# A change to a kernel

A Trainium2 kernel in Tile for eight cores. Each change is traced through the code before it is run; then its result is given, and at the end why.

## The kernel

This version passes the check below. Parts that the changes do not touch are left out, as marked.

~~~python
import numpy as np
import ml_dtypes
import concourse.bass as bass
import concourse.tile as tile
from concourse import mybir
from concourse.masks import make_identity
BF = mybir.dt.bfloat16
F32 = mybir.dt.float32
ACT = mybir.ActivationFunctionType
ALU = mybir.AluOpType
G8 = [list(range(8))]
CORES = ("core_a", "core_b", "hbm")
def input_shard_spec():
    return {"x": (None, CORES, None, None)}
def kernel(tc, ins, outs):
    nc = tc.nc
    out = outs[0]
    PSUM = bass.MemoryType.PSUM
    bfnp = ml_dtypes.bfloat16
    rows = np.arange(128)
    mx_np = np.zeros((128, 2, 16, 16), np.float32)
    for r in range(128):
        mx_np[r, (r // 16) % 2, r % 16, :] = 1.0
    mx_np = mx_np.astype(bfnp)
    cm_np = np.zeros((128, 8), np.float32)
    cm_np[rows, rows // 16] = 1.0
    cm_np = cm_np.astype(bfnp)
    gm_np = np.zeros((128, 4), np.float32)
    gm_np[rows, rows // 32] = 1.0
    hm_np = np.zeros((8, 128, 2), np.float32)
    for r in range(8):
        hm_np[r, :, 0] = 0.0 if r % 2 == 0 else 1.0
        hm_np[r, :, 1] = 1.0 if r % 2 == 0 else 0.0
    mx_d = nc.inline_tensor(mx_np.reshape(128, 512), name="mx_c")
    cm_d = nc.inline_tensor(cm_np, name="cm_c")
    gm_d = nc.inline_tensor(gm_np, name="gm_c")
    hm_d = nc.inline_tensor(hm_np, name="hm_c")
    with (
        tc.tile_pool(name="cst", bufs=1) as cst,
        tc.tile_pool(name="wk", bufs=1) as wk,
        tc.tile_pool(name="dr", bufs=1, space=bass.MemoryType.DRAM) as dr,
    ):
        pid_act = nc.scalar.partition_id()
        pid_dve = nc.vector.partition_id()
        ident = cst.tile([128, 128], BF, name="ident")
        make_identity(nc, ident[:])
        xtok = wk.tile([128, 4, 128], BF, name="xtok")
        win = [cst.tile([128, 4, 128], BF, name=f"win{m}") for m in range(2)]
        cw = [cst.tile([128, 2, 4], BF, name=f"cw{m}") for m in range(2)]
        cb = [cst.tile([128, 2], BF, name=f"cb{m}") for m in range(2)]
        wx = [cst.tile([40, 256], BF, name=f"wx{m}") for m in range(2)]
        wdt = [cst.tile([128, 2, 8], BF, name=f"wdt{m}") for m in range(2)]
        bdt = [cst.tile([128, 256], BF, name=f"bdt{m}") for m in range(2)]
        alog = [cst.tile([128, 2, 16], BF, name=f"alog{m}") for m in range(2)]
        dsk = [cst.tile([128, 2], BF, name=f"dsk{m}") for m in range(2)]
        wout = [cst.tile([128, 256], BF, name=f"wout{m}") for m in range(2)]
        cwt = [cst.tile([128, 1152], BF, name=f"cwt{i}") for i in range(2)]
        mx = cst.tile([128, 2, 256], BF, name="mx")
        cmk = cst.tile([128, 8], BF, name="cmk")
        gm = cst.tile([128, 4], F32, name="gm")
        hm = cst.tile([128, 2], F32, name="hm")
        gb = cst.tile([128, 4], BF, name="gb")
        def W(n, m):
            return ins[f"L0_conv_{n}{m + 1}"]
        nc.sync.dma_start(out=xtok[:], in_=ins["x"][:, :, :, :].rearrange("b c (t r) w -> (c t) b (r w)", t=8))
        for m in range(2):
            nc.sync.dma_start(out=cw[m][:], in_=W("conv_w", m)[:, :].rearrange("(p k) j -> p k j", k=2))
            nc.sync.dma_start(out=win[m][:].rearrange("p (h k) c -> p h k c", h=2), in_=W("W_in", m)[:, :].rearrange("(h p k) c -> p h k c", h=2, k=2))
            nc.gpsimd.dma_start(out=alog[m][:], in_=W("A_log", m)[:, :].rearrange("(p k) n -> p k n", k=2))
        for m in range(2):
# ... lines 71 to 80 left out
        for m in range(2):
            nc.sync.dma_start(out=wout[m][:], in_=W("W_out", m)[:, :])
        par = cst.tile([128, 2, 2, 2], F32, name="par")
        aexp = cst.tile([128, 2, 32], F32, name="aexp")
        arep = cst.tile([128, 2, 2, 8, 16], BF, name="arep")
        abc = cst.tile([128, 2, 256], BF, name="abc")
        cwf = cst.tile([128, 2, 8], F32, name="cwf")
        gbf = cst.tile([128, 4], F32, name="gbf")
        onesc = cst.tile([128, 2], F32, name="onesc")
        onesE = cst.tile([128, 128], F32, name="onesE")
        one1 = cst.tile([128, 128], BF, name="one1")
        xT = wk.tile([128, 560], BF, name="xT")
        xS = wk.tile([128, 4, 128], BF, name="xS")
        xP = wk.tile([128, 4, 2, 8, 8], BF, name="xP")
        xcY = wk.tile([128, 2, 2, 4, 2, 8, 8], BF, name="xcY")
        perm = cst.tile([128, 2, 8, 8], BF, name="perm")
        wcT = cst.tile([128, 2, 2, 4, 128], BF, name="wcT")
        wzT = cst.tile([128, 2, 2, 128], BF, name="wzT")
        wxT = cst.tile([128, 2, 2, 40], BF, name="wxT")
        wxC = cst.tile([128, 2, 2, 8, 16], BF, name="wxC")
        wdtT = cst.tile([8, 2, 2, 128], BF, name="wdtT")
        wdd = cst.tile([128, 2, 2, 2, 128], BF, name="wdd")
        woT = cst.tile([128, 2, 2, 128], BF, name="woT")
        diagD = cst.tile([128, 2, 2, 128], BF, name="diagD")
        diagC = wk.tile([128, 2, 2, 4, 128], BF, name="diagC")
        sgn = cst.tile([128, 2, 1152], BF, name="sgn")
        esum = cst.tile([128, 2], F32, name="esum")
        ejk = cst.tile([128, 128], F32, name="ejk")
        cT = cst.tile([128, 2, 9, 128], BF, name="cT")
        eb = cst.tile([128, 2], F32, name="eb")
        enE = cst.tile([128, 1], F32, name="enE")
        geE = cst.tile([128, 1], F32, name="geE")
        xc = wk.tile([128, 2, 2, 512], BF, name="xc")
        zs = wk.tile([128, 2, 4, 256], BF, name="zs")
        dt = wk.tile([128, 2, 4, 256], BF, name="dt")
        uT = wk.tile([128, 2, 4, 256], BF, name="uT")
        bcT = wk.tile([128, 2, 4, 32], BF, name="bcT")
        bc2 = wk.tile([128, 2, 4, 16], F32, name="bc2")
        cbs = wk.tile([128, 2, 4], F32, name="cbs")
        dcb = wk.tile([128, 2, 4, 128], BF, name="dcb")
        bm = wk.tile([128, 2, 2, 256], BF, name="bm")
        zz = wk.tile([128, 2048], BF, name="zz")
        BM8 = {}
        BD = [dr.tile([1, 128, 2048], BF, name=f"bd{m}") for m in range(2)]
        cm = wk.tile([128, 2, 8, 4, 2, 4, 8], BF, name="cm")
        xs = wk.tile([128, 4, 128], BF, name="xs")
        st = wk.tile([128, 4, 2], F32, name="st")
        sqj = wk.tile([128, 128], F32, name="sqj")
        big = wk.tile([128, 64 + 4096 + 64], BF, name="big")
        dm = wk.tile([128, 512], BF, name="dm")
        AE = [wk.tile([128, 4, 512], BF, name=f"ae{m}") for m in range(2)]
        man = tc.manual_schedule()
        man.__enter__()
        nc.vector.memset(dm[:], 0.0)
        nc.scalar.activation(ejk[:, 0:1], dm[:, 0:1], ACT.Exp)
        nc.gpsimd.memset(xT[:, 0:48], 0.0)
        nc.gpsimd.memset(one1[:], 0.0)
        nc.gpsimd.memset(one1[0:1, :], 1.0)
        nc.vector.memset(zz[:], 0.0)
        for m in range(2):
            nc.sync.dma_start(out=cm[:, m, :, :, :, :, :].rearrange("p a b c d e -> p (a b c d e)"), in_=zz[:])
            nc.sync.dma_start(out=BD[m][0, :, :], in_=zz[:])
        nc.sync.dma_start(out=gm[:], in_=gm_d[:, :])
        for i, nm in enumerate(["gamma0", "beta0", "gamma1", "beta1"]):
            nc.sync.dma_start(out=gb[:, i : i + 1], in_=ins["L1_conv_" + nm][:].unsqueeze(1))
        scp = tc.alloc_tile_pool(name="scp", bufs=1)
        AT = {}
        DD = {}
        MODE = ["S", "P"]
        def aload(m, lb, t0=0, t1=8):
            a = scp.tile([128, 8, 512], BF, name=f"a{m}", tag=f"a{m}", bufs=3)
            AT[m, lb] = a
            nc.sync.dma_start(
                out=a[:, t0:t1, :].rearrange("p t f -> p (t f)"),
                in_=DD[m][lb, :, 2 * t0 : 2 * t1, :].rearrange("s a d -> s (a d)").unsqueeze(1).broadcast_to([8, 16, (t1 - t0) * 512]),
            )
        def amul(eng, m, lb, t0, t1):
            a = AT[m, lb][:, t0:t1, :].rearrange("p t (q d) -> p (t q) d", q=2)
            eng.tensor_tensor(a, a, abc[:, m, :].unsqueeze(1).broadcast_to([128, 2 * (t1 - t0), 256]), op=ALU.mult)
        def aexpo(m, lb, t0, t1):
            a = AT[m, lb][:, t0:t1, :]
            nc.scalar.activation(a, a, ACT.Exp)
        def bload(m, lb):
            b8 = scp.tile([128, 8, 256], BF, name=f"bm8{m}", tag=f"bm8{m}", bufs=2)
            BM8[m, lb] = b8
            nc.sync.dma_start(out=b8[:].rearrange("p t f -> p (t f)"), in_=BD[m][0, :, :])
        def bwrite(m, lb):
            bdv = BD[m][:]
            nc.sync.dma_start(
                out=bass.AP(tensor=bdv.tensor, offset=bdv.offset, ap=[[2048 + 16, 128], [1, 16]]),
                in_=bcT[:, m, lb, 0:16],
            )
        def bmask(eng, m, lb):
            eng.tensor_tensor(
                bm[:, m, :, :].rearrange("p a (s n) -> p a s n", n=16),
                bcT[:, m, lb, 0:16].unsqueeze(1).unsqueeze(1).broadcast_to([128, 2, 16, 16]),
                mx[:].rearrange("p a (s n) -> p a s n", n=16),
                op=ALU.mult,
            )
        with tc.tile_pool(name="pf", bufs=1, space=PSUM) as pf:
            def warm(n):
                wu = pf.tile([128, 512], F32, name="wu", tag="x", bufs=4)
                for _ in range(n):
                    nc.tensor.matmul(wu[:], dm[:, 0:128], dm[:], start=True, stop=True)
            def px(m, k):
                p = pf.tile([128, 512], F32, name="px", tag="x", bufs=4)
                for j in range(4):
                    nc.tensor.matmul(p[:], wcT[:, m, k, j, :], xT[:, j * 16 : j * 16 + 512], start=(j == 0), stop=(j == 3))
                nc.scalar.activation(xc[:, m, k, :], p[:], ACT.Silu, bias=par[:, m, 0, k : k + 1])
# ... lines 190 to 197 left out
            def pw(m, k):
                p = pf.tile([128, 512], F32, name="pw", tag="w", bufs=2)
# ... lines 200 to 205 left out
            def wdt_t(m):
                ptd = pf.tile([8, 2, 128], BF, name="ptd", tag="tr", bufs=2)
                for k in range(2):
                    nc.tensor.transpose(ptd[:, k, :], wdt[m][:, k, :], ident[:])
                nc.vector.tensor_copy(wdtT[:, m, :, :], ptd[:])
            def wx_t(m):
                ptx = pf.tile([128, 2, 40], BF, name="ptx", tag="tr", bufs=2)
                for k in range(2):
                    nc.tensor.transpose(ptx[:, k, :], wx[m][:, k:256:2], ident[0:40, 0:40])
                nc.vector.tensor_copy(wxT[:, m, :, :], ptx[:])
                nc.vector.tensor_copy(wxC[:, m, :, :, :], wxT[:, m, :, 24:40].unsqueeze(2).broadcast_to([128, 2, 8, 16]))
            def pdd(m):
                p = pf.tile([128, 512], F32, name="pdd", tag="w", bufs=2)
                for k in range(2):
                    nc.tensor.matmul(p[:, k * 256 : (k + 1) * 256], wx[m][0:8, k:256:2], wdtT[:, m, :, :].rearrange("r k d -> r (k d)"), start=True, stop=True)
                nc.vector.tensor_copy(wdd[:, m, :, :, :].rearrange("p a b d -> p (a b d)"), p[:])
            def a_rep(m):
                nc.gpsimd.tensor_scalar(
                    arep[:, m, :, :, :],
                    aexp[:, m, :].rearrange("p (k n) -> p k n", k=2).unsqueeze(2).broadcast_to([128, 2, 8, 16]),
                    -1.0,
                    None,
                    op0=ALU.mult,
                )
            def a_t(m):
                pta = pf.tile([128, 2, 128], BF, name="pta", tag="tr", bufs=2)
                for k in range(2):
                    nc.tensor.transpose(pta[:, k, :], arep[:, m, k, :, :].rearrange("p s n -> p (s n)"), ident[:])
                nc.vector.tensor_copy(abc[:, m, :], pta[:].rearrange("p k d -> p (k d)"))
            def wz_t(m):
                ptz = pf.tile([128, 2, 128], BF, name="ptz", tag="tr", bufs=2)
                for k in range(2):
                    nc.tensor.transpose(ptz[:, k, :], win[m][:, 2 + k, :], ident[:])
                nc.vector.tensor_copy(wzT[:, m, :, :], ptz[:])
            def pz(m, h):
                p = pf.tile([128, 2, 256], F32, name="pz", tag="x", bufs=4)
                for i in range(2):
                    lb = 2 * h + i
                    nc.tensor.matmul(p[:, i, :], xP[:, lb, :, :, :].rearrange("c q t s -> c (q t s)"), wzT[:, m, :, :].rearrange("p k d -> p (k d)"), start=(i == 0), stop=(i == 1), skip_group_check=True)
                nc.scalar.activation(zs[:, m, 2 * h : 2 * h + 2, :], p[:], ACT.Silu)
            def xproj(m):
                pb = pf.tile([128, 4, 32], F32, name="pb", tag="w", bufs=2)
# ... lines 248 to 254 left out
            def cmask(m):
                pr = pf.tile([128, 512], F32, name="pr", tag="w", bufs=2)
# ... lines 257 to 266 left out
            def xcy(m):
                for k in range(2):
                    for q in range(2):
                        nc.gpsimd.tensor_copy(
                            xcY[:, m, k, :, q, :, :],
                            xc[:, m, k, :].rearrange("c (a t q s) -> c a t q s", a=4, t=8, q=2)[:, :, :, q, :],
                        )
            def pdt(m, h):
                p = pf.tile([128, 2, 256], F32, name="pdt", tag="x", bufs=4)
# ... lines 276 to 300 left out
            def umul(m, h, pf=pf, nb=2):
                ptc = pf.tile([128, 2, 2, 128], BF, name="ptc", tag="tr", bufs=nb)
# ... lines 303 to 312 left out
            def wo_t(m, pf, nb):
                pto = pf.tile([128, 2, 128], BF, name="pto", tag="tr", bufs=nb)
                for k in range(2):
                    nc.tensor.transpose(pto[:, k, :], wout[m][:, k:256:2], ident[:])
                nc.scalar.activation(woT[:, m, :, :], pto[:], ACT.Copy)
            def early(m, t, pool=pf, tag="x", nb=4):
                pfd = pool.tile([128, 2, 256], F32, name="pfd", tag=tag, bufs=nb)
# ... lines 320 to 335 left out
            for m in range(2):
                DD[m] = dr.tile([4, 8, 16, 256], BF, name=f"dd{m}")
# ... lines 338 to 341 left out
            pxt = pf.tile([128, 4, 128], BF, name="pxt", tag="tr", bufs=2)
# ... lines 343 to 414 left out
        with tc.tile_pool(name="ps", bufs=1, space=PSUM) as ps, tc.tile_pool(name="sc", bufs=1) as sc:
            H = {}
            Y = {}
            BT = {}
# ... lines 419 to 430 left out
            def bstep(m, l):
                if l > 31 or (MODE[m] == "P" and l > 30):
                    return
                h = ps.tile([128, 512], F32, name=f"h{m}", tag=f"h{m}", bufs=2)
                if MODE[m] == "P":
                    H[m, l] = h[:]
                    bmat(m, l, h, l == 0)
                else:
                    bmat(m, l, h, True)
                    bt = sc.tile([128, 512], BF, name=f"b{m}", tag=f"b{m}", bufs=8)
                    H[m, l] = bt[:]
                    nc.scalar.activation(bt[:], h[:], ACT.Copy)
            def av(m, l):
                lb, t = l // 8, l % 8
                return AE[m][:, t, :] if l < 4 else AT[m, lb][:, t, :]
            def mstep(m, l):
                a = av(m, l)
                nc.vector.tensor_tensor(a, a, H[m, l - 1], op=ALU.mult)
                if l < 31 and MODE[m] == "P":
                    nc.tensor.matmul(H[m, l], ident[:], a, start=False, stop=True, skip_group_check=True)
            def hstep(m, l):
                if MODE[m] == "S":
                    nc.vector.tensor_tensor(H[m, l], av(m, l), H[m, l], op=ALU.add)
# ... lines 454 to 472 left out
            def yinit(lb):
                y = ps.tile([128, 2, 256], F32, name="y", tag="y", bufs=2)
# ... lines 475 to 480 left out
            YGS = {}
            def op_gate(lb):
                yg = sc.tile([128, 4, 128], BF, name="yg", tag="yg", bufs=2)
                YGS[lb] = yg
                nc.vector.tensor_tensor(yg[:].rearrange("p (m k) d -> p m (k d)", m=2), Y[lb][:], zs[:, :, lb, :], op=ALU.mult)
            def op_trans(lb):
                pyt = ps.tile([128, 4, 128], BF, name="pyt", tag="tr", bufs=1)
                for i in range(4):
                    nc.tensor.transpose(pyt[:, i, :], YGS[lb][:, i, :], ident[:])
                ygT = sc.tile([128, 4, 128], BF, name="ygT", tag="ygT", bufs=2)
                nc.scalar.activation(
                    ygT[:].rearrange("p i (q s t) -> p (i q) t s", q=2, t=8),
                    pyt[:].rearrange("p i (q t s) -> p (i q) t s", q=2, t=8),
                    ACT.Copy,
                )
                YGS[lb] = ygT
            def op_out(lb):
                po = ps.tile([128, 128], F32, name="po", tag="o", bufs=1)
                nc.tensor.matmul(po[:], xS[:, lb, :], ident[:], start=True, stop=False)
                for i in range(4):
                    nc.tensor.matmul(po[:], YGS[lb][:, i, :], woT[:, i // 2, i % 2, :], start=False, stop=(i == 3))
                nc.scalar.activation(xs[:, lb, :], po[:], ACT.Copy, accum_out=st[:, lb, 0:1])
                incs.append(
                    cc.remote_dma_broadcast_einops(
                        big[lb::4, 64:4160].rearrange("p (b t f) -> p b t f", b=4, t=8),
                        xs[:, lb, :],
                        remote_sem=cc.sems[0],
                        repeat="R (g b t) f -> S (R g) b t f",
                        sizes={"b": 4, "t": 8},
                    )
                )
                nc.scalar.activation(sqj[:], po[:], ACT.Square, accum_out=st[:, lb, 1:2])
            def unit(U):
                r = U % 8
                return r % 2, 1 + U // 8, (r // 2) * 2, (r // 2) * 2 + 2
            def cv_sgn(i, h):
                if h == 0:
                    nc.vector.tensor_scalar(sgn[:, i, :], cwt[i][:], 3.0e38, 1.0, op0=ALU.mult, op1=ALU.min)
                else:
                    nc.vector.tensor_scalar(sgn[:, i, :], sgn[:, i, :], -1.0, None, op0=ALU.max)
            def cv_trans(i, g):
                sv_ = sgn[:, i, :].rearrange("o (i a) -> o a i", a=9)
                pcw = ps.tile([128, 3, 128], BF, name="pcw", tag="tr", bufs=1)
                for j in range(3):
                    nc.tensor.transpose(pcw[:, j, :], sv_[:, g * 3 + j, :], ident[:])
                nc.scalar.activation(cT[:, i, g * 3 : g * 3 + 3, :], pcw[:], ACT.Copy)
            def cv_mean(i):
                sv_ = sgn[:, i, :].rearrange("o (i a) -> o a i", a=9)
                wv_ = cwt[i][:].rearrange("o (i a) -> o a i", a=9)
                pee = ps.tile([128, 128], F32, name="pee", tag="o", bufs=1)
                for j in range(9):
                    nc.tensor.matmul(pee[:], sv_[:, j, :], wv_[:, j, :], start=(j == 0), stop=(j == 8))
                nc.vector.scalar_tensor_tensor(ejk[:], pee[:], 1.0, ident[:], op0=ALU.mult, op1=ALU.mult, accum_out=esum[:, i : i + 1])
            def cv_fin():
                nc.vector.tensor_copy(gbf[:], gb[:])
                pe = ps.tile([128, 2], F32, name="pe", tag="o", bufs=1)
                nc.tensor.matmul(pe[:], onesE[:], esum[:], start=True, stop=True)
                nc.vector.tensor_copy(eb[:], pe[:])
                nc.vector.tensor_scalar(enE[:], eb[:, 0:1], eb[:, 0:1], -1.0, op0=ALU.mult, op1=ALU.mult)
                nc.vector.tensor_tensor(geE[:], gbf[:, 2:3], eb[:, 0:1], op=ALU.mult)
            dve_x = {l: [] for l in range(40)}
            pe_x = {l: [] for l in range(40)}
            act_x = {l: [] for l in range(40)}
            pool_x = {l: [] for l in range(40)}
            sp_x = {l: [] for l in range(40)}
            for m in range(2):
                dve_x[1 + m].append(lambda m=m: amul(nc.vector, m, 0, 4, 6))
                act_x[2 + m].append(lambda m=m: aexpo(m, 0, 4, 6))
                pool_x[0].append(lambda m=m: amul(nc.gpsimd, m, 0, 6, 8))
                act_x[3 + m].append(lambda m=m: aexpo(m, 0, 6, 8))
# ... lines 551 to 563 left out
            for m in range(2):
                sp_x[2].append(lambda m=m: aload(m, 2))
                sp_x[9].append(lambda m=m: aload(m, 3))
                sp_x[1].append(lambda m=m: bwrite(m, 2))
                sp_x[1].append(lambda m=m: bload(m, 2))
                sp_x[16].append(lambda m=m: bwrite(m, 3))
                sp_x[16].append(lambda m=m: bload(m, 3))
                sp_x[5].append(lambda m=m: nc.sync.dma_start(out=cwt[m][:], in_=ins[f"L1_conv_w{m}"][:, :, :, :].rearrange("o i a b -> o (i a b)")))
            for i in range(2):
                for h in range(2):
                    dve_x[22 + 2 * i + h].append(lambda i=i, h=h: cv_sgn(i, h))
                for g in range(3):
                    pe_x[26 + 3 * i + g - (i == 1)].append(lambda i=i, g=g: cv_trans(i, g))
                pe_x[29 + 2 * i].append(lambda i=i: cv_mean(i))
            def dcbs(lb):
                for m in range(2):
                    if MODE[m] == "P":
                        nc.vector.tensor_scalar(dcb[:, m, lb, :], perm[:].rearrange("p q t s -> p (q t s)"), cbs[:, m, lb : lb + 1], None, op0=ALU.mult)
            for m in range(2):
                pe_x[4 + m].append(lambda m=m: umul(m, 1, ps, 1))
                pe_x[6 + m].append(lambda m=m: wo_t(m, ps, 1))
            for lb in range(4):
                dve_x[max(1, 8 * lb - 4)].insert(0, lambda lb=lb: dcbs(lb))
            pe_x[2].insert(0, lambda: yinit(0))
            pe_x[2].append(lambda: [ystep(m, l) for l in range(3) for m in range(2)])
            for m in range(2):
                dve_x[1].insert(m, lambda m=m: early(m, 3, ps, "y", 2))
                act_x[2].insert(m, lambda m=m: nc.scalar.activation(AE[m][:, 3, :], AE[m][:, 3, :], ACT.Exp))
            def run(q, l):
                for f in q[l]:
                    f()
            big_ready = [nc.gpsimd.memset(big[:, 0:64], 0.0), nc.gpsimd.memset(big[:, 4160:4224], 0.0)]
            nc.gpsimd.memset(onesc[:, 0:1], -1.0 / 4096.0)
            nc.gpsimd.memset(onesc[:, 1:2], 1.0 / 4096.0)
            nc.gpsimd.memset(onesE[:], 1.0 / 147456.0)
            incs = []
            with tc.collective(replica_groups=G8, shared_outs=[big[:]], sems=1) as cc:
                bstep(0, 0)
# ... lines 602 to 606 left out
                for m in range(2):
                    early(m, 2, ps, "y", 2)
                    nc.scalar.activation(AE[m][:, 2, :], AE[m][:, 2, :], ACT.Exp)
                bstep(0, 2)
                bstep(0, 3)
                run(pool_x, 0)
                for l in range(1, 32):
# ... lines 614 to 620 left out
                    if l > 2:
                        for m in range(2):
                            ystep(m, l)
                    run(pe_x, l)
                    run(pool_x, l)
                    run(sp_x, l)
                op_gate(3)
                op_trans(3)
                op_out(3)
                cv_fin()
                cc.wait_inc(cc.sems[0], sum(incs), acquire=[big[:]])
        pid_pool = nc.gpsimd.partition_id()
        nc.gpsimd.dma_start(out=hm[:], in_=hm_d[bass.ds(pid_pool, 1), :, :].rearrange("a p f -> (a p) f"))
        man.__exit__(None, None, None)
        scp.release()
        with tc.tile_pool(name="pe", bufs=1, space=PSUM) as pb_, tc.tile_pool(name="fin", bufs=1) as fin:
            stx = fin.tile([128, 2, 4, 4], F32, name="stx")
            nc.vector.tensor_tensor(
                stx[:],
                st[:].rearrange("p l j -> p j l").unsqueeze(2).broadcast_to([128, 2, 4, 4]),
                gm[:].unsqueeze(1).unsqueeze(3).broadcast_to([128, 2, 4, 4]),
                op=ALU.mult,
            )
            pst = pb_.tile([16, 2], F32, name="pst")
            for j in range(2):
                nc.tensor.matmul(pst[:, j : j + 1], stx[:, j, :, :].rearrange("p g l -> p (g l)"), onesc[:, j : j + 1], start=True, stop=True)
            s16 = fin.tile([16, 2], F32, name="s16")
            nc.vector.tensor_copy(s16[:], pst[:])
            s128 = fin.tile([128, 2], F32, name="s128")
            with tc.collective(replica_groups=G8, shared_outs=[s128[:]], sems=1) as cc:
                inc = cc.remote_dma_broadcast_einops(s128[:], s16[:], remote_sem=cc.sems[0], repeat="R p f -> S (R p) f")
                cc.wait_inc(cc.sems[0], inc, acquire=[s128[:]])
            mhalf = fin.tile([128, 1], F32, name="mhalf")
            nc.gpsimd.memset(mhalf[:], -0.5)
            sm = fin.tile([128, 8], F32, name="sm")
            def bn(nm, ex2, escale, gcol, bcol, o):
                nc.vector.scalar_tensor_tensor(sm[:, o : o + 1], nm, nm, ex2, op0=ALU.mult, op1=ALU.subtract)
                nc.vector.tensor_scalar(sm[:, o : o + 1], sm[:, o : o + 1], escale, 1e-5, op0=ALU.mult, op1=ALU.add)
                nc.gpsimd.tensor_tensor(sm[:, o + 3 : o + 4], sm[:, o : o + 1], mhalf[:], op=ALU.pow)
                nc.vector.tensor_tensor(sm[:, o + 1 : o + 2], sm[:, o + 3 : o + 4], gcol, op=ALU.mult)
                nc.vector.scalar_tensor_tensor(sm[:, o + 2 : o + 3], nm, sm[:, o + 1 : o + 2], bcol, op0=ALU.mult, op1=ALU.add)
                return sm[:, o + 1 : o + 2], sm[:, o + 2 : o + 3]
            sc0, bi0 = bn(s128[:, 0:1], s128[:, 1:2], -1.0, gbf[:, 0:1], gbf[:, 1:2], 0)
            xpad = fin.tile([128, 20, 34], BF, name="xpad")
            nc.gpsimd.memset(xpad[:], 0.0)
            nc.scalar.activation(
                xpad[:, :, 1:33],
                big[:, bass.ds(pid_act * 512, 640)].rearrange("p (r w) -> p r w", w=32),
                ACT.Relu,
                bias=bi0,
                scale=sc0,
            )
            nc.vector.tensor_scalar(xpad[:, 0:2, 1:33], xpad[:, 0:2, 1:33], hm[:, 0:1], None, op0=ALU.mult)
            nc.vector.tensor_scalar(xpad[:, 18:20, 1:33], xpad[:, 18:20, 1:33], hm[:, 1:2], None, op0=ALU.mult)
            res = fin.tile([128, 512], BF, name="res")
            nc.vector.tensor_copy(res[:], big[:, bass.ds(pid_dve * 512 + 64, 512)])
            pc1 = [pb_.tile([128, 9, 32], F32, name=f"pc1{i}") for i in range(2)]
            for i in range(2):
                for j in range(9):
                    dy, dx = j // 3, j % 3
                    nc.tensor.matmul(pc1[i][:], cT[:, 0, j, :], xpad[:, 9 * i + dy : 9 * i + dy + 9, dx : dx + 32], start=(j == 0), stop=(j == 8))
            bns = fin.tile([128, 2, 6], F32, name="bns")
            nc.vector.bn_stats(bns[:, 0, :], pc1[0][:, 1:9, :].rearrange("p r w -> p (r w)"))
            nc.vector.bn_stats(bns[:, 1, :], pc1[1][:, 0:8, :].rearrange("p r w -> p (r w)"))
            mv = fin.tile([128, 2], F32, name="mv")
            nc.vector.bn_aggr(mv[:], bns[:])
            sv = fin.tile([128, 2], F32, name="sv")
            nc.vector.tensor_scalar(sv[:, 0:1], mv[:, 0:1], -0.125, None, op0=ALU.mult)
            nc.vector.scalar_tensor_tensor(sv[:, 1:2], mv[:, 0:1], mv[:, 0:1], mv[:, 1:2], op0=ALU.mult, op1=ALU.add)
            sall = fin.tile([128, 8, 2], F32, name="sall")
            with tc.collective(replica_groups=G8, shared_outs=[sall[:]], sems=1) as cc:
                inc = cc.remote_dma_broadcast_einops(sall[:], sv[:], remote_sem=cc.sems[0], repeat="R p f -> S p R f")
                cc.wait_inc(cc.sems[0], inc, acquire=[sall[:]])
            sg = fin.tile([128, 2], F32, name="sg")
            nc.vector.tensor_reduce(sg[:], sall[:].rearrange("p r f -> p f r"), axis=mybir.AxisListType.X, op=ALU.add)
            nc.vector.tensor_scalar(sg[:, 1:2], sg[:, 1:2], 0.125, None, op0=ALU.mult)
            sc1, bi1 = bn(sg[:, 0:1], sg[:, 1:2], enE[:], geE[:], gbf[:, 3:4], 4)
            ypad = fin.tile([128, 18, 34], BF, name="ypad")
            nc.gpsimd.memset(ypad[:], 0.0)
            for i in range(2):
                nc.scalar.activation(ypad[:, 9 * i : 9 * i + 9, 1:33], pc1[i][:], ACT.Relu, bias=bi1, scale=sc1)
            nc.vector.tensor_scalar(ypad[:, 0:1, 1:33], ypad[:, 0:1, 1:33], hm[:, 0:1], None, op0=ALU.mult)
            nc.vector.tensor_scalar(ypad[:, 17:18, 1:33], ypad[:, 17:18, 1:33], hm[:, 1:2], None, op0=ALU.mult)
            pc2 = pb_.tile([128, 16, 32], F32, name="pc2")
            for j in range(9):
                dy, dx = j // 3, j % 3
                nc.tensor.matmul(pc2[:], cT[:, 1, j, :], ypad[:, dy : dy + 16, dx : dx + 32], start=(j == 0), stop=(j == 8))
            fo = fin.tile([128, 512], BF, name="fo")
            nc.vector.scalar_tensor_tensor(fo[:], pc2[:].rearrange("p r w -> p (r w)"), eb[:, 1:2], res[:], op0=ALU.mult, op1=ALU.add)
            fall = fin.tile([128, 8, 512], BF, name="fall")
            with tc.collective(replica_groups=G8, shared_outs=[fall[:]], sems=1) as cc:
                inc = cc.remote_dma_broadcast_einops(fall[:], fo[:], remote_sem=cc.sems[0], repeat="R p f -> S p R f")
                cc.wait_inc(cc.sems[0], inc, acquire=[fall[:]])
            nc.sync.dma_start(
                out=out[:, :, :, :].rearrange("b c h w -> c b (h w)"),
                in_=fall[:].rearrange("p (b a) f -> p b (a f)", b=4),
            )
~~~

## The check

Each version is built for the chip and then run in the instruction-level simulator with its race detector on. The run must end, and the outputs must be finite and agree with the reference within bounds. A version can fail by a data race, a semaphore race, a deadlock, NaN or inf, wrong values, a read of memory that it has not written, or a refusal by the build. The simulator fills memory that was never written with NaN and refuses most reads of bytes that still belong to an earlier tile. Tile gives a tile its slot at its first write; tiles of one tag take their slots in the order in which the code first writes them, while other ready work may be reordered; a deadlock over slots is found when the kernel is built. The race detector takes semaphore waits and drains, with what follows from them, as order. Queue order serves between TensorE's matmuls and transposes, except in the row-tile case below; on another engine it does not order a compute instruction's write after an earlier compute instruction's read, whatever the distance. It also counts as data races, when nothing orders them, two engines on one PSUM bank and 32-partition quadrant, reads included; two matmuls from different row tiles of one tiling mode into one bank and quadrant; and two Pool instructions in which different Q7 cores both read or both write the same 16 partitions, the cores being counted from each operand's start partition. A wait on an engine's compute instruction covers its earlier compute instructions. Most reads of SBUF or PSUM bytes last written under another tensor's name are refused, padding included.

## Change 1, to the kernel above

~~~diff
--- before.py
+++ after.py
@@ -25,8 +25,11 @@
     cm_np = np.zeros((128, 8), np.float32)
     cm_np[rows, rows // 16] = 1.0
     cm_np = cm_np.astype(bfnp)
-    gm_np = np.zeros((128, 4), np.float32)
-    gm_np[rows, rows // 32] = 1.0
+    gm_np = np.zeros((128, 2, 4, 4, 4), np.float32)
+    for lb in range(4):
+        gm_np[rows, 0, lb, rows // 32, lb] = 1.0 / 4096.0
+        gm_np[rows, 1, lb, rows // 32, lb] = -1.0 / 4096.0
+    gm_np = gm_np.reshape(128, 128)
     hm_np = np.zeros((8, 128, 2), np.float32)
     for r in range(8):
         hm_np[r, :, 0] = 0.0 if r % 2 == 0 else 1.0
@@ -57,7 +60,7 @@
         cwt = [cst.tile([128, 1152], BF, name=f"cwt{i}") for i in range(2)]
         mx = cst.tile([128, 2, 256], BF, name="mx")
         cmk = cst.tile([128, 8], BF, name="cmk")
-        gm = cst.tile([128, 4], F32, name="gm")
+        gm = cst.tile([128, 2, 4, 16], F32, name="gm")
         hm = cst.tile([128, 2], F32, name="hm")
         gb = cst.tile([128, 4], BF, name="gb")
         def W(n, m):
@@ -86,7 +89,6 @@
         abc = cst.tile([128, 2, 256], BF, name="abc")
         cwf = cst.tile([128, 2, 8], F32, name="cwf")
         gbf = cst.tile([128, 4], F32, name="gbf")
-        onesc = cst.tile([128, 2], F32, name="onesc")
         onesE = cst.tile([128, 128], F32, name="onesE")
         one1 = cst.tile([128, 128], BF, name="one1")
         xT = wk.tile([128, 560], BF, name="xT")
@@ -109,7 +111,7 @@
         cT = cst.tile([128, 2, 9, 128], BF, name="cT")
         eb = cst.tile([128, 2], F32, name="eb")
         enE = cst.tile([128, 1], F32, name="enE")
-        geE = cst.tile([128, 1], F32, name="geE")
+        gam1 = cst.tile([128, 1], F32, name="gam1")
         xc = wk.tile([128, 2, 2, 512], BF, name="xc")
         zs = wk.tile([128, 2, 4, 256], BF, name="zs")
         dt = wk.tile([128, 2, 4, 256], BF, name="dt")
@@ -126,7 +128,24 @@
         xs = wk.tile([128, 4, 128], BF, name="xs")
         st = wk.tile([128, 4, 2], F32, name="st")
         sqj = wk.tile([128, 128], F32, name="sqj")
-        big = wk.tile([128, 64 + 4096 + 64], BF, name="big")
+        big = wk.tile([128, 4736], BF, name="big")
+        s128 = wk.tile([128, 3], F32, name="s128")
+        sall = wk.tile([128, 9, 4], F32, name="sall")
+        fall = [wk.tile([128, 8, 256], BF, name=f"fall{i}") for i in range(2)]
+        xpad = wk.tile([128, 36, 34], BF, name="xpad")
+        ypad = wk.tile([128, 18, 34], BF, name="ypad")
+        hmx = cst.tile([128, 2, 2, 32], BF, name="hmx")
+        sm = cst.tile([128, 12], F32, name="sm")
+        ep0 = cst.tile([16, 3], F32, name="ep0")
+        mhalf = cst.tile([128, 1], F32, name="mhalf")
+        s16 = cst.tile([16, 3], F32, name="s16")
+        bns = cst.tile([128, 2, 6], F32, name="bns")
+        sv = cst.tile([128, 4], F32, name="sv")
+        sg = cst.tile([128, 4], F32, name="sg")
+        hx = cst.tile([128, 2, 2, 32], BF, name="hx")
+        hy = cst.tile([128, 2, 32], BF, name="hy")
+        res = wk.tile([128, 512], BF, name="res")
+        fo = wk.tile([128, 2, 256], BF, name="fo")
         dm = wk.tile([128, 512], BF, name="dm")
         AE = [wk.tile([128, 4, 512], BF, name=f"ae{m}") for m in range(2)]
         man = tc.manual_schedule()
@@ -140,7 +159,7 @@
         for m in range(2):
             nc.sync.dma_start(out=cm[:, m, :, :, :, :, :].rearrange("p a b c d e -> p (a b c d e)"), in_=zz[:])
             nc.sync.dma_start(out=BD[m][0, :, :], in_=zz[:])
-        nc.sync.dma_start(out=gm[:], in_=gm_d[:, :])
+        nc.sync.dma_start(out=gm[:].rearrange("p a b c -> p (a b c)"), in_=gm_d[:, :])
         for i, nm in enumerate(["gamma0", "beta0", "gamma1", "beta1"]):
             nc.sync.dma_start(out=gb[:, i : i + 1], in_=ins["L1_conv_" + nm][:].unsqueeze(1))
         scp = tc.alloc_tile_pool(name="scp", bufs=1)
@@ -515,15 +534,18 @@
                 return r % 2, 1 + U // 8, (r // 2) * 2, (r // 2) * 2 + 2
             def cv_sgn(i, h):
                 if h == 0:
-                    nc.vector.tensor_scalar(sgn[:, i, :], cwt[i][:], 3.0e38, 1.0, op0=ALU.mult, op1=ALU.min)
+                    nc.gpsimd.tensor_scalar(sgn[:, i, :], cwt[i][:], 3.0e38, 1.0, op0=ALU.mult, op1=ALU.min)
                 else:
-                    nc.vector.tensor_scalar(sgn[:, i, :], sgn[:, i, :], -1.0, None, op0=ALU.max)
+                    nc.gpsimd.tensor_scalar(sgn[:, i, :], sgn[:, i, :], -1.0, None, op0=ALU.max)
             def cv_trans(i, g):
                 sv_ = sgn[:, i, :].rearrange("o (i a) -> o a i", a=9)
-                pcw = ps.tile([128, 3, 128], BF, name="pcw", tag="tr", bufs=1)
+                pcw = ps.tile([128, 3, 128], BF, name="pcw", tag=f"h{(3 * i + g) % 2}", bufs=2)
                 for j in range(3):
                     nc.tensor.transpose(pcw[:, j, :], sv_[:, g * 3 + j, :], ident[:])
-                nc.scalar.activation(cT[:, i, g * 3 : g * 3 + 3, :], pcw[:], ACT.Copy)
+                if g == 1:
+                    nc.vector.tensor_copy(cT[:, i, g * 3 : g * 3 + 3, :], pcw[:])
+                else:
+                    nc.scalar.activation(cT[:, i, g * 3 : g * 3 + 3, :], pcw[:], ACT.Copy)
             def cv_mean(i):
                 sv_ = sgn[:, i, :].rearrange("o (i a) -> o a i", a=9)
                 wv_ = cwt[i][:].rearrange("o (i a) -> o a i", a=9)
@@ -532,12 +554,12 @@
                     nc.tensor.matmul(pee[:], sv_[:, j, :], wv_[:, j, :], start=(j == 0), stop=(j == 8))
                 nc.vector.scalar_tensor_tensor(ejk[:], pee[:], 1.0, ident[:], op0=ALU.mult, op1=ALU.mult, accum_out=esum[:, i : i + 1])
             def cv_fin():
-                nc.vector.tensor_copy(gbf[:], gb[:])
                 pe = ps.tile([128, 2], F32, name="pe", tag="o", bufs=1)
                 nc.tensor.matmul(pe[:], onesE[:], esum[:], start=True, stop=True)
                 nc.vector.tensor_copy(eb[:], pe[:])
-                nc.vector.tensor_scalar(enE[:], eb[:, 0:1], eb[:, 0:1], -1.0, op0=ALU.mult, op1=ALU.mult)
-                nc.vector.tensor_tensor(geE[:], gbf[:, 2:3], eb[:, 0:1], op=ALU.mult)
+                nc.vector.tensor_scalar(enE[:], eb[:, 0:1], eb[:, 0:1], 1.0e-30, op0=ALU.mult, op1=ALU.max)
+                nc.vector.reciprocal(enE[:], enE[:])
+                nc.vector.tensor_scalar(sall[:, 8, 2:3], enE[:], 8.0e-5, None, op0=ALU.mult)
             dve_x = {l: [] for l in range(40)}
             pe_x = {l: [] for l in range(40)}
             act_x = {l: [] for l in range(40)}
@@ -571,10 +593,21 @@
                 sp_x[5].append(lambda m=m: nc.sync.dma_start(out=cwt[m][:], in_=ins[f"L1_conv_w{m}"][:, :, :, :].rearrange("o i a b -> o (i a b)")))
             for i in range(2):
                 for h in range(2):
-                    dve_x[22 + 2 * i + h].append(lambda i=i, h=h: cv_sgn(i, h))
-                for g in range(3):
-                    pe_x[26 + 3 * i + g - (i == 1)].append(lambda i=i, g=g: cv_trans(i, g))
-                pe_x[29 + 2 * i].append(lambda i=i: cv_mean(i))
+                    pool_x[24 + 2 * i + h].append(lambda i=i, h=h: cv_sgn(i, h))
+            pool_x[28].append(lambda: [nc.gpsimd.memset(xpad[:], 0.0), nc.gpsimd.memset(ypad[:], 0.0)])
+            def small_prep():
+                nc.gpsimd.tensor_copy(gbf[:], gb[:])
+                nc.gpsimd.memset(ep0[:], 0.0)
+                nc.gpsimd.memset(ep0[:, 1:2], 1e-5)
+                nc.gpsimd.memset(mhalf[:], -0.5)
+                nc.gpsimd.memset(sall[:, 8, :], 0.0)
+                nc.gpsimd.tensor_scalar(gam1[:], gbf[:, 2:3], 8.0**0.5, None, op0=ALU.mult)
+                nc.gpsimd.tensor_copy(hmx[:].rearrange("p a b w -> p a (b w)"), hm[:].unsqueeze(2).broadcast_to([128, 2, 64]))
+            def hm_load():
+                pid_pool = nc.gpsimd.partition_id()
+                nc.gpsimd.dma_start(out=hm[:], in_=hm_d[bass.ds(pid_pool, 1), :, :].rearrange("a p f -> (a p) f"))
+            pool_x[23].append(hm_load)
+            pool_x[29].append(small_prep)
             def dcbs(lb):
                 for m in range(2):
                     if MODE[m] == "P":
@@ -592,12 +625,10 @@
             def run(q, l):
                 for f in q[l]:
                     f()
-            big_ready = [nc.gpsimd.memset(big[:, 0:64], 0.0), nc.gpsimd.memset(big[:, 4160:4224], 0.0)]
-            nc.gpsimd.memset(onesc[:, 0:1], -1.0 / 4096.0)
-            nc.gpsimd.memset(onesc[:, 1:2], 1.0 / 4096.0)
+            big_ready = [nc.gpsimd.memset(big[:, 0:64], 0.0), nc.gpsimd.memset(big[:, 4160:4736], 0.0)]
             nc.gpsimd.memset(onesE[:], 1.0 / 147456.0)
             incs = []
-            with tc.collective(replica_groups=G8, shared_outs=[big[:]], sems=1) as cc:
+            with tc.collective(replica_groups=G8, shared_outs=[big[:], s128[:], sall[:], fall[0][:], fall[1][:]], sems=5) as cc:
                 bstep(0, 0)
                 for m in range(2):
                     nc.scalar.activation(AE[m][:, 1, :], AE[m][:, 1, :], ACT.Exp)
@@ -624,94 +655,104 @@
                     run(pe_x, l)
                     run(pool_x, l)
                     run(sp_x, l)
-                op_gate(3)
-                op_trans(3)
+                yg = sc.tile([128, 4, 128], BF, name="yg", tag="yg", bufs=2)
+                ygT = sc.tile([128, 4, 128], BF, name="ygT", tag="ygT", bufs=2)
+                for m in (1, 0):
+                    nc.vector.tensor_tensor(yg[:, 2 * m : 2 * m + 2, :].rearrange("p k d -> p (k d)"), Y[3][:, m, :], zs[:, m, 3, :], op=ALU.mult)
+                for m in (1, 0):
+                    pyt = ps.tile([128, 2, 128], BF, name="pyt", tag="tr" if m else "o", bufs=1)
+                    for k in range(2):
+                        nc.tensor.transpose(pyt[:, k, :], yg[:, 2 * m + k, :], ident[:])
+                    o_ = ygT[:, 2 * m : 2 * m + 2, :].rearrange("p i (q s t) -> p (i q) t s", q=2, t=8)
+                    i_ = pyt[:].rearrange("p i (q t s) -> p (i q) t s", q=2, t=8)
+                    if m:
+                        nc.scalar.activation(o_, i_, ACT.Copy)
+                    else:
+                        nc.vector.tensor_copy(o_, i_)
+                YGS[3] = ygT
                 op_out(3)
+                pst = ps.tile([16, 3], F32, name="pst", tag="y", bufs=2)
+                for lb in range(3):
+                    nc.tensor.matmul(pst[:, 0:2], gm[:, 0, lb, :], st[:, lb, :], start=(lb == 0), stop=False, skip_group_check=True)
+                    nc.tensor.matmul(pst[:, 2:3], gm[:, 1, lb, :], st[:, lb, 0:1], start=False, stop=False, skip_group_check=True)
+                cv_trans(0, 0)
+                cv_trans(0, 1)
+                nc.tensor.matmul(pst[:, 0:2], gm[:, 0, 3, :], st[:, 3, :], start=False, stop=False, skip_group_check=True)
+                nc.tensor.matmul(pst[:, 2:3], gm[:, 1, 3, :], st[:, 3, 0:1], start=False, stop=True, skip_group_check=True)
+                nc.vector.tensor_tensor(s16[:], pst[:], ep0[:], op=ALU.add)
+                inc1 = cc.remote_dma_broadcast_einops(s128[:], s16[:], remote_sem=cc.sems[1], repeat="R p f -> S (R p) f")
+                cc.wait_inc(cc.sems[0], sum(incs), acquire=[big[:]])
+                cc.wait_inc(cc.sems[1], inc1, acquire=[s128[:]])
+                cv_trans(0, 2)
+                for g in range(3):
+                    cv_trans(1, g)
+                cv_mean(0)
+                cv_mean(1)
                 cv_fin()
-                cc.wait_inc(cc.sems[0], sum(incs), acquire=[big[:]])
-        pid_pool = nc.gpsimd.partition_id()
-        nc.gpsimd.dma_start(out=hm[:], in_=hm_d[bass.ds(pid_pool, 1), :, :].rearrange("a p f -> (a p) f"))
+                def warm2(n):
+                    wu = ps.tile([128, 512], F32, name="wu", tag="y", bufs=2)
+                    for _ in range(n):
+                        nc.tensor.matmul(wu[:], dm[:, 0:128], dm[:], start=True, stop=True)
+                warm2(6)
+                nc.vector.tensor_copy(res[:], big[:, bass.ds(pid_dve * 512 + 64, 512)])
+                nc.vector.scalar_tensor_tensor(sm[:, 0:1], s128[:, 2:3], s128[:, 0:1], s128[:, 1:2], op0=ALU.mult, op1=ALU.add)
+                nc.gpsimd.tensor_tensor(sm[:, 1:2], sm[:, 0:1], mhalf[:], op=ALU.pow)
+                nc.vector.tensor_tensor(sm[:, 2:3], s128[:, 2:3], gbf[:, 0:1], op=ALU.mult)
+                nc.vector.tensor_tensor(sm[:, 3:4], sm[:, 1:2], gbf[:, 0:1], op=ALU.mult)
+                nc.vector.scalar_tensor_tensor(sm[:, 4:5], sm[:, 2:3], sm[:, 1:2], gbf[:, 1:2], op0=ALU.mult, op1=ALU.add)
+                sc0, bi0 = sm[:, 3:4], sm[:, 4:5]
+                for r0, r1 in ((2, 13), (13, 18)):
+                    nc.scalar.activation(
+                        xpad[:, r0:r1, 1:33],
+                        big[:, bass.ds(pid_act * 512 + 32 * r0, 32 * (r1 - r0))].rearrange("p (r w) -> p r w", w=32),
+                        ACT.Relu,
+                        bias=bi0,
+                        scale=sc0,
+                    )
+                halo = big[:, bass.ds(pid_dve * 512, 1152)].rearrange("p (g r w) -> p g r w", g=2, w=32)[:, :, 0:2, :]
+                nc.vector.tensor_scalar(hx[:], halo, sc0, bi0, op0=ALU.mult, op1=ALU.add)
+                nc.vector.scalar_tensor_tensor(
+                    xpad[:].rearrange("p (g r) w -> p g r w", g=2)[:, :, 0:2, 1:33], hx[:], 0.0, hmx[:], op0=ALU.max, op1=ALU.mult
+                )
+                pc1 = []
+                for i, (r0, r1) in enumerate(((0, 10), (10, 16))):
+                    p = ps.tile([128, r1 - r0, 32], F32, name="pc1", tag="h0", bufs=2)
+                    pc1.append(p)
+                    for j in range(9):
+                        dy, dx = j // 3, j % 3
+                        nc.tensor.matmul(p[:], cT[:, 0, j, :], xpad[:, r0 + 1 + dy : r1 + 1 + dy, dx : dx + 32], start=(j == 0), stop=(j == 8))
+                    nc.vector.bn_stats(bns[:, i, :], p[:].rearrange("p r w -> p (r w)"))
+                pch = ps.tile([128, 2, 32], F32, name="pch", tag="h1", bufs=2)
+                for j in range(9):
+                    dy, dx = j // 3, j % 3
+                    nc.tensor.matmul(pch[:], cT[:, 0, j, :], xpad[:, dy : dy + 18 : 17, dx : dx + 32], start=(j == 0), stop=(j == 8))
+                nc.vector.bn_aggr(sv[:, 0:2], bns[:])
+                nc.vector.scalar_tensor_tensor(sv[:, 2:3], sv[:, 0:1], sv[:, 0:1], sv[:, 1:2], op0=ALU.mult, op1=ALU.add)
+                nc.vector.tensor_scalar(sv[:, 3:4], sv[:, 0:1], -0.125, None, op0=ALU.mult)
+                inc2 = cc.remote_dma_broadcast_einops(sall[:, 0:8, :], sv[:], remote_sem=cc.sems[2], repeat="R p f -> S p R f")
+                cc.wait_inc(cc.sems[2], inc2, acquire=[sall[:]])
+                warm2(9)
+                nc.vector.tensor_reduce(sg[:], sall[:].rearrange("p r f -> p f r"), axis=mybir.AxisListType.X, op=ALU.add)
+                nc.vector.scalar_tensor_tensor(sm[:, 6:7], sg[:, 0:1], sg[:, 3:4], sg[:, 2:3], op0=ALU.mult, op1=ALU.add)
+                nc.gpsimd.tensor_tensor(sm[:, 7:8], sm[:, 6:7], mhalf[:], op=ALU.pow)
+                nc.vector.tensor_tensor(sm[:, 8:9], sg[:, 3:4], gam1[:], op=ALU.mult)
+                nc.vector.tensor_tensor(sm[:, 9:10], sm[:, 7:8], gam1[:], op=ALU.mult)
+                nc.vector.scalar_tensor_tensor(sm[:, 10:11], sm[:, 8:9], sm[:, 7:8], gbf[:, 3:4], op0=ALU.mult, op1=ALU.add)
+                sc1, bi1 = sm[:, 9:10], sm[:, 10:11]
+                for i, (r0, r1) in enumerate(((1, 11), (11, 17))):
+                    nc.scalar.activation(ypad[:, r0:r1, 1:33], pc1[i][:], ACT.Relu, bias=bi1, scale=sc1)
+                nc.vector.tensor_scalar(hy[:], pch[:], sc1, bi1, op0=ALU.mult, op1=ALU.add)
+                nc.vector.scalar_tensor_tensor(ypad[:, 0:18:17, 1:33], hy[:], 0.0, hmx[:, :, 0, :], op0=ALU.max, op1=ALU.mult)
+                for h in range(2):
+                    pc2 = ps.tile([128, 8, 32], F32, name="pc2", tag="h1", bufs=2)
+                    for j in range(9):
+                        dy, dx = j // 3, j % 3
+                        nc.tensor.matmul(pc2[:], cT[:, 1, j, :], ypad[:, 8 * h + dy : 8 * h + dy + 8, dx : dx + 32], start=(j == 0), stop=(j == 8))
+                    nc.vector.scalar_tensor_tensor(fo[:, h, :], pc2[:].rearrange("p r w -> p (r w)"), eb[:, 1:2], res[:, 256 * h : 256 * h + 256], op0=ALU.mult, op1=ALU.add)
+                    inc3 = cc.remote_dma_broadcast_einops(fall[h][:], fo[:, h, :], remote_sem=cc.sems[3 + h], repeat="R p f -> S p R f")
+                ov = out[:, :, :, :].rearrange("b c (a h r) w -> h c b a (r w)", a=2, h=2)
+                for h in range(2):
+                    cc.wait_inc(cc.sems[3 + h], inc3, acquire=[fall[h][:]])
+                    nc.sync.dma_start(out=ov[h], in_=fall[h][:].rearrange("p (b a) f -> p b a f", b=4))
         man.__exit__(None, None, None)
         scp.release()
-        with tc.tile_pool(name="pe", bufs=1, space=PSUM) as pb_, tc.tile_pool(name="fin", bufs=1) as fin:
-            stx = fin.tile([128, 2, 4, 4], F32, name="stx")
-            nc.vector.tensor_tensor(
-                stx[:],
-                st[:].rearrange("p l j -> p j l").unsqueeze(2).broadcast_to([128, 2, 4, 4]),
-                gm[:].unsqueeze(1).unsqueeze(3).broadcast_to([128, 2, 4, 4]),
-                op=ALU.mult,
-            )
-            pst = pb_.tile([16, 2], F32, name="pst")
-            for j in range(2):
-                nc.tensor.matmul(pst[:, j : j + 1], stx[:, j, :, :].rearrange("p g l -> p (g l)"), onesc[:, j : j + 1], start=True, stop=True)
-            s16 = fin.tile([16, 2], F32, name="s16")
-            nc.vector.tensor_copy(s16[:], pst[:])
-            s128 = fin.tile([128, 2], F32, name="s128")
-            with tc.collective(replica_groups=G8, shared_outs=[s128[:]], sems=1) as cc:
-                inc = cc.remote_dma_broadcast_einops(s128[:], s16[:], remote_sem=cc.sems[0], repeat="R p f -> S (R p) f")
-                cc.wait_inc(cc.sems[0], inc, acquire=[s128[:]])
-            mhalf = fin.tile([128, 1], F32, name="mhalf")
-            nc.gpsimd.memset(mhalf[:], -0.5)
-            sm = fin.tile([128, 8], F32, name="sm")
-            def bn(nm, ex2, escale, gcol, bcol, o):
-                nc.vector.scalar_tensor_tensor(sm[:, o : o + 1], nm, nm, ex2, op0=ALU.mult, op1=ALU.subtract)
-                nc.vector.tensor_scalar(sm[:, o : o + 1], sm[:, o : o + 1], escale, 1e-5, op0=ALU.mult, op1=ALU.add)
-                nc.gpsimd.tensor_tensor(sm[:, o + 3 : o + 4], sm[:, o : o + 1], mhalf[:], op=ALU.pow)
-                nc.vector.tensor_tensor(sm[:, o + 1 : o + 2], sm[:, o + 3 : o + 4], gcol, op=ALU.mult)
-                nc.vector.scalar_tensor_tensor(sm[:, o + 2 : o + 3], nm, sm[:, o + 1 : o + 2], bcol, op0=ALU.mult, op1=ALU.add)
-                return sm[:, o + 1 : o + 2], sm[:, o + 2 : o + 3]
-            sc0, bi0 = bn(s128[:, 0:1], s128[:, 1:2], -1.0, gbf[:, 0:1], gbf[:, 1:2], 0)
-            xpad = fin.tile([128, 20, 34], BF, name="xpad")
-            nc.gpsimd.memset(xpad[:], 0.0)
-            nc.scalar.activation(
-                xpad[:, :, 1:33],
-                big[:, bass.ds(pid_act * 512, 640)].rearrange("p (r w) -> p r w", w=32),
-                ACT.Relu,
-                bias=bi0,
-                scale=sc0,
-            )
-            nc.vector.tensor_scalar(xpad[:, 0:2, 1:33], xpad[:, 0:2, 1:33], hm[:, 0:1], None, op0=ALU.mult)
-            nc.vector.tensor_scalar(xpad[:, 18:20, 1:33], xpad[:, 18:20, 1:33], hm[:, 1:2], None, op0=ALU.mult)
-            res = fin.tile([128, 512], BF, name="res")
-            nc.vector.tensor_copy(res[:], big[:, bass.ds(pid_dve * 512 + 64, 512)])
-            pc1 = [pb_.tile([128, 9, 32], F32, name=f"pc1{i}") for i in range(2)]
-            for i in range(2):
-                for j in range(9):
-                    dy, dx = j // 3, j % 3
-                    nc.tensor.matmul(pc1[i][:], cT[:, 0, j, :], xpad[:, 9 * i + dy : 9 * i + dy + 9, dx : dx + 32], start=(j == 0), stop=(j == 8))
-            bns = fin.tile([128, 2, 6], F32, name="bns")
-            nc.vector.bn_stats(bns[:, 0, :], pc1[0][:, 1:9, :].rearrange("p r w -> p (r w)"))
-            nc.vector.bn_stats(bns[:, 1, :], pc1[1][:, 0:8, :].rearrange("p r w -> p (r w)"))
-            mv = fin.tile([128, 2], F32, name="mv")
-            nc.vector.bn_aggr(mv[:], bns[:])
-            sv = fin.tile([128, 2], F32, name="sv")
-            nc.vector.tensor_scalar(sv[:, 0:1], mv[:, 0:1], -0.125, None, op0=ALU.mult)
-            nc.vector.scalar_tensor_tensor(sv[:, 1:2], mv[:, 0:1], mv[:, 0:1], mv[:, 1:2], op0=ALU.mult, op1=ALU.add)
-            sall = fin.tile([128, 8, 2], F32, name="sall")
-            with tc.collective(replica_groups=G8, shared_outs=[sall[:]], sems=1) as cc:
-                inc = cc.remote_dma_broadcast_einops(sall[:], sv[:], remote_sem=cc.sems[0], repeat="R p f -> S p R f")
-                cc.wait_inc(cc.sems[0], inc, acquire=[sall[:]])
-            sg = fin.tile([128, 2], F32, name="sg")
-            nc.vector.tensor_reduce(sg[:], sall[:].rearrange("p r f -> p f r"), axis=mybir.AxisListType.X, op=ALU.add)
-            nc.vector.tensor_scalar(sg[:, 1:2], sg[:, 1:2], 0.125, None, op0=ALU.mult)
-            sc1, bi1 = bn(sg[:, 0:1], sg[:, 1:2], enE[:], geE[:], gbf[:, 3:4], 4)
-            ypad = fin.tile([128, 18, 34], BF, name="ypad")
-            nc.gpsimd.memset(ypad[:], 0.0)
-            for i in range(2):
-                nc.scalar.activation(ypad[:, 9 * i : 9 * i + 9, 1:33], pc1[i][:], ACT.Relu, bias=bi1, scale=sc1)
-            nc.vector.tensor_scalar(ypad[:, 0:1, 1:33], ypad[:, 0:1, 1:33], hm[:, 0:1], None, op0=ALU.mult)
-            nc.vector.tensor_scalar(ypad[:, 17:18, 1:33], ypad[:, 17:18, 1:33], hm[:, 1:2], None, op0=ALU.mult)
-            pc2 = pb_.tile([128, 16, 32], F32, name="pc2")
-            for j in range(9):
-                dy, dx = j // 3, j % 3
-                nc.tensor.matmul(pc2[:], cT[:, 1, j, :], ypad[:, dy : dy + 16, dx : dx + 32], start=(j == 0), stop=(j == 8))
-            fo = fin.tile([128, 512], BF, name="fo")
-            nc.vector.scalar_tensor_tensor(fo[:], pc2[:].rearrange("p r w -> p (r w)"), eb[:, 1:2], res[:], op0=ALU.mult, op1=ALU.add)
-            fall = fin.tile([128, 8, 512], BF, name="fall")
-            with tc.collective(replica_groups=G8, shared_outs=[fall[:]], sems=1) as cc:
-                inc = cc.remote_dma_broadcast_einops(fall[:], fo[:], remote_sem=cc.sems[0], repeat="R p f -> S p R f")
-                cc.wait_inc(cc.sems[0], inc, acquire=[fall[:]])
-            nc.sync.dma_start(
-                out=out[:, :, :, :].rearrange("b c h w -> c b (h w)"),
-                in_=fall[:].rearrange("p (b a) f -> p b (a f)", b=4),
-            )
~~~

### Trace

1. The diff, in order.
 - `gm_np` becomes a 128x128 table and `gm` becomes [128,2,4,16]. `onesc` goes, and `geE` gives way to `gam1`.
 - `big` grows to 4736. `s128`, `sall`, `fall`, `xpad`, `ypad`, `res`, `fo` and small tiles move to `wk`/`cst`.
 - `cv_sgn` moves to GpSimd. `cv_trans` uses tags `h0`/`h1`. `cv_fin` computes 8*eps/E^2 into `sall[:, 8, 2:3]`.
 - `pool_x` gains the signs, `hm_load`, two memsets and `small_prep`.
 - One collective with `sems=5` replaces four. The tail runs under the manual schedule in pool `ps`.
 - Block 3's gating is split over tags `tr` and `o`. The BN sums become a PSUM group, the halo is a separate path, and the output leaves in two halves.

2. The statistics table. `gm_np[rows, 0, lb, rows // 32, lb]` puts 1/4096 in column (p//32)*4+lb, the order of the old `"p g l -> p (g l)"`. So `pst[:, 0:2]` gives mean and E[x^2], and `pst[:, 2:3]`, from the negative half, gives -mean. `ep0` adds 1e-5 to column 1. Then `sm[:, 0:1]` = (-mean)(mean) + E[x^2] + eps, column 3 is gamma*rstd and column 4 is beta - mean*gamma*rstd. This is the old formula.

3. Do the mixed starts in `pst` spoil each other? Only `lb == 0` on columns 0:2 has `start=True`. The Trainium skill's PSUM page states that this clears the bits of the whole bank over the written quadrant. The first write to column 2 has `start=False`, finds its bit clear and overwrites. Later matmuls add: lb 1, 2, then 3. The two `cv_trans` calls between use banks of `h0` and `h1`, so their clears do not reach `pst`.

4. Bank count: h0 2, h1 2, y 2, tr 1, o 1, eight in all.
 - Tag y: Y[2], Y[3], `pst`, `wu`, `wu`. `pst` needs Y[2], last read by `op_gate(2)`, whose call is not printed. The first `wu` needs Y[3], read by the two gate multiplies above it. The second `wu` needs `pst`, read by the `s16` add.
 - Tag o: `pyt` (m=0) is read by the vector copy, then `po`, `pee`, `pee`, `pe`, each with its reader before the next writer.
 - Tag h0: pcw(0,0), pcw(0,2), pcw(1,1), then `pc1` twice. Both `pc1` stay live to the ReLU and nothing follows them.
 - Tag h1: pcw(0,1), pcw(1,0), pcw(1,2), `pch`, `pc2`, `pc2`. The last needs `pch`, read by the `hy` line earlier.
 No cycle appears.

5. PSUM pairs on two engines: `pyt` is read by ScalarE in bank tr and VectorE in bank o. `pc1` is read by ScalarE while VectorE reads `pch`, in h0 against h1. `po` is read by ScalarE alone. Two engines never share a bank without a dependency.

6. Geometry. xpad row r holds `big[pid*512 + 32*r]`; rows 2..17 are the core's own. Output row o needs xpad rows o+1..o+3, and the slice `r0 + 1 + dy` gives that. `dy : dy + 18 : 17` picks dy and dy+17: for output -1 rows 0,1,2 and for output 16 rows 17,18,19. `halo` splits 1152 elements into 2x18x32 and takes rows 0,1 and 18,19. The `(g r)` view of the 36-row xpad writes those same rows. For pid 7 the end is 3584+1152 = 4736, the size of `big`; the memset covers 4160:4736. ypad rows 1..16 come from `pc1`, and 0 and 17 from `hy`. `pc2` half h reads rows 8h+dy..8h+dy+7, at most 17.

7. Masks and first writes. `hm_load` runs at 23 and `hmx` is made at 29, value hm[:, g] for both rows and 32 columns. `gbf`, `ep0`, `mhalf` and `gam1` are also written at 29, before their readers. xpad and ypad borders are cleared at 28. Sign jobs sit at 24..27, after the weight load at 5. `sall[:, 8, :]` is zeroed at 29 and column 2 is set in `cv_fin`; rows 0..7 arrive from peers.

8. Second BN. `sv` = mean, var, mean^2+var, -mean/8. Summing nine rows gives sg0 = 8M, sg3 = -M, sg2 = 8E2 + 8e-5/E^2. So sm6 = 8(var + 1e-5/E^2), and gam1 = gamma*sqrt(8) cancels the 8. The old gamma*E/sqrt(E^2 var + eps) is the same number for E > 0. `bn_stats` now sees 320 and 192 elements; the mean is right only if `bn_aggr` weighs by count. Its six fields per chunk fit that, but the Trainium skill does not say.

9. Semaphores. Each exchange has its own: 0 big, 1 s128, 2 sall, 3 and 4 the halves of `fall`. `inc3` is overwritten at h=1 and used for both waits; both sends have one shape, [128,256] into [128,8,256], so the counts should agree. Every send precedes its wait in code, and none needs a later one from a peer. Does the local write of `sall[:, 8, :]` inside the collective race with peers? Peers write `sall[:, 0:8, :]`; the bytes are disjoint, and the reduce follows both the acquire and the vector write.

10. Space. With scp at 65536 B, sc at 12288, cst about 37.8 kB and wk about 80.6 kB, the printed tiles come to about 196.3 kB per partition of roughly 213.0 kB. The margin is above 16 kB, though unprinted tiles may take some of it.

11. Operand legality. GpSimd compute touches only SBUF, `cwt`, `sgn`, `gb`, `hm`, `sall` and `xpad` among others. VectorE takes at most one PSUM tensor input per instruction (`pst` with `ep0`, `pc2` with `res`). The halo `scalar_tensor_tensor` writes steps 612, 34, 1, which is three free dims. The Trainium skill says `tensor_tensor` takes three 3-D patterns with no room for an immediate; for `scalar_tensor_tensor` it does not give a limit, so this stays a risk of refusal. The output DMA has c, b, a and a 256-element run, four dims on the DRAM side, another unproven shape; its index map 16a + 8h + r with core (b a) is right.

12. Output map: `fo[:, h, :]` adds `res[:, 256h : 256h+256]`, rows 8h..8h+7, matching `pc2` and `ov[h]`. `res` reads `big` after the sems[0] acquire. Names local to the old tail (`fin`, `pb_`, `bn`, `stx`) have no remaining reader.

13. Weighing. The bodies of `bmat`, `ystep`, `umul` and `early` are partly unseen, but the change leaves them as they are. No printed line shows a race, cycle, unwritten read or wrong number. The riskiest new access is the read of `sall` row 8 beside peer writes, closed by `cc.wait_inc(cc.sems[2], inc2, acquire=[sall[:]])` and by disjoint rows. What could still spoil it is a build refusal, from the three-dim halo write or the four-dim store. The forecast is a pass, with refusal as the main alternative.

Verdict before the run: it passes the check (chance of passing: 61 in 100).

### Result

The version was refused by the build.

~~~text
AssertionError: scalar_tensor_tensor: out lowers to [[1224, 128], [612, 2], [34, 2], [1, 32]], which has 3 free dimensions of more than one element; the compiler back end takes at most two besides the partition dimension (contiguous dimensions merge: slice or rearrange the operand so that they do, or issue one scalar_tensor_tensor per outer index) (the compiler back end: "ScalarTensorTensor instruction requires 2D or 3D inputs")
~~~

## Trying a fix

Step 11 found this: the halo `scalar_tensor_tensor` writes `xpad` with `[612, 2], [34, 2], [1, 32]`, one free dimension over the two allowed. A repair must issue one instruction per `g`. The `ypad[:, 0:18:17, 1:33]` write has only two.

~~~diff
--- before.py
+++ after.py
@@ -712,7 +712,8 @@
                 halo = big[:, bass.ds(pid_dve * 512, 1152)].rearrange("p (g r w) -> p g r w", g=2, w=32)[:, :, 0:2, :]
                 nc.vector.tensor_scalar(hx[:], halo, sc0, bi0, op0=ALU.mult, op1=ALU.add)
-                nc.vector.scalar_tensor_tensor(
-                    xpad[:].rearrange("p (g r) w -> p g r w", g=2)[:, :, 0:2, 1:33], hx[:], 0.0, hmx[:], op0=ALU.max, op1=ALU.mult
-                )
+                for g in range(2):
+                    nc.vector.scalar_tensor_tensor(
+                        xpad[:, 18 * g : 18 * g + 2, 1:33], hx[:, g, :, :], 0.0, hmx[:, g, :, :], op0=ALU.max, op1=ALU.mult
+                    )
                 pc1 = []
                 for i, (r0, r1) in enumerate(((0, 10), (10, 16))):
~~~

Each write now lowers to `[34, 2], [1, 32]`, two free dimensions, while the slices of `hx` and `hmx` are contiguous. Rows 0, 1, 18 and 19 receive the same values as intended, and no tile, bank or count changes. The refusal stopped the build here, so later lines are unproven: the four-dimensional store, the acquires of `sall` and `fall`, and the slots of `h0`, `h1` and `y`. A pass is somewhat likelier than a second fault. Chance of passing: 64 in 100.

The patched version was refused by the build.

~~~text
ValueError: Unable to balance aps with more than 3 dims for APs out and fall0_208 with shapes [128, 4, 2, 256] and [128, 8, 1, 256]; aps [[1024, 128], [131072, 4], [512, 2], [1, 256]] and [[2048, 128], [256, 8], [1, 1], [1, 256]]
Generated at kernel.py:757
ant_traceback:   File "test.py", line 546, in test_kernel
_ret = kernel(tc, ins, outs)
File "kernel.py", line 757, in kernel
nc.sync.dma_start(out=ov[h], in_=fall[h][:].rearrange("p (b a) f -> p b a f", b=4))
I-1437:  SP DMACopy wait:S[DMAHW0_88]>=112 wait:S[DMAHOSTGEN3_88]>=32 wait:S[collective_3_88]>=16 out=[sym_ap(out)] in=[sym_ap(fall0_208)] queue=qSPDynamicHW mode=Copy oob_is_err=True cce_op=AluOpType.bypass single_packet=False ant_dge_precooked=False  update:S[DMAHW0_88]+=16 layer=timed_kernel
~~~

### A second try, on top of the first

The run shows the first fault gone; the four-dimensional store that step 11 doubted now shows. For the first half, `out` has aps `[1024, 128], [131072, 4], [512, 2], [1, 256]`. A batch steps 131072, the other half image 512, and each run is 256, so none of these dimensions merge. The source `fall0_208` has `[2048, 128], [256, 8], [1, 1], [1, 256]`: its eight ranks merge, but the two sides cannot be balanced within three dimensions. The store line of change 1 sets this off, because `ov` separates `a` from `(r w)` by taking one `h`; the old store kept `(a f)` whole. A repair has to remove one dimension. Fixing `a` leaves channel, batch and a 256-element run on both sides and keeps the two-part exchange, so each half is stored by two disjoint DMAs.

~~~diff
--- before.py
+++ after.py
@@ -755,5 +755,6 @@
                 for h in range(2):
                     cc.wait_inc(cc.sems[3 + h], inc3, acquire=[fall[h][:]])
-                    nc.sync.dma_start(out=ov[h], in_=fall[h][:].rearrange("p (b a) f -> p b a f", b=4))
+                    for a in range(2):
+                        nc.sync.dma_start(out=ov[h, :, :, a, :], in_=fall[h][:].rearrange("p (b a) f -> p b a f", b=4)[:, :, a, :])
         man.__exit__(None, None, None)
         scp.release()
~~~

The destination becomes `[1024, 128], [131072, 4], [1, 256]` and the source `[2048, 128], [512, 4], [1, 256]`, three dimensions each. The four stores cover disjoint parts of `out` and each waits through the acquire of its half. No tile or semaphore slot is added. The refused store closes the tail, so most of the code before it was accepted by the build. What remains is the simulator: races around the shared buffers, unwritten reads and numbers, which no run has tested yet. Chance of passing: 75 in 100.

The patched version passed the check.

The last run confirms that both refusals are gone: the two halo writes and four stores build, and the races and values of the whole tail pass the check; the patched version was not run on a chip. The patch cures the fault for the check and adds no wait. It gives up only the single halo instruction and the single store per half; the two-part exchange stays. Splitting the store by batch would also leave three dimensions, untested. One instruction per `g` was a choice, although the first try says that a repair must do it: the message also offers an operand rearranged so that its dimensions merge. Before the last run the simulator was not all that remained either: the second refusal stopped the build, so the rest of the build was also open.

## Why change 1 failed

Two limits decide the case, and both come from the messages. A `scalar_tensor_tensor` operand may keep at most two free dimensions once contiguous ones are merged; the message names the output, and the line it quotes speaks of inputs. The two sides of a plain DMA copy have to balance within three dimensions, the partition or channel dimension included.

Before the change the printed halo and store lines kept within both limits, though the old store's side in `out` already had three dimensions. The halo rows were masked by `tensor_scalar` on slices such as `xpad[:, 0:2, 1:33]`, two free dimensions each, and the one store kept each core's 512 elements whole, so `(a f)` was one run of 1024. The similar new write `ypad[:, 0:18:17, 1:33]` has two free dimensions (step 578, count 2, then 32) and stands unchanged in the patched version.

On a chip. The build refuses this version, so no program exists and nothing reaches a chip.

The trace in hindsight. Step 11 had both faults in hand. It worked out "steps 612, 34, 1, which is three free dims" and counted "four dims on the DRAM side", then left each as a risk. Step 13 named both as what could spoil the change, yet ranked a pass above them.

The skill's page on DVE scalar operands says that `s3s3d3_tt` takes three 3-D patterns and has no immediate. That form is not this instruction, yet it is a warning that an operation on two tensors has a tight pattern limit. The printed shapes already showed which dimensions merge; the exact limits were first printed in the messages. No printed line before the change uses either operand shape in these instructions, so refusal deserved more weight.

The first message hid the second: the build stopped at the halo write and had not reached the store. Step 9's account of the waits holds: `inc3` serves both halves, and the patched version keeps that.

To carry over. When a change makes one instruction or DMA work through a strided, regrouped view, lower each operand to step and count pairs, merge contiguous ones, and count what is left: more than two free dimensions in an operand of a `scalar_tensor_tensor`, or sides of a DMA copy that do not balance within three dimensions in all, are refused by the build. A refusal can hide another one later in the code, so count every new view.
